# A change to a kernel

A Trainium2 kernel in raw Bass. Each change is traced through the code before it is run; then its result is given, and at the end why.

## The inputs

From the reference program:

~~~python
kernel_name = 'mk_adj_ffn_d2_adj_r2_e56d70'
~~~

The reference program's inputs, by name, type and shape:

~~~text
x: float32 [32, 256, 128]
adj: float32 [32, 256, 256]
L0_gnn_W1: float32 [5, 128, 256]
L0_gnn_b1: float32 [5, 256]
L0_gnn_W2: float32 [5, 256, 128]
L0_gnn_b2: float32 [5, 128]
L0_gnn_fusion_w: float32 [5]
L0_ffn_U_i: float32 [128, 128]
L0_ffn_V_i: float32 [128, 128]
L0_ffn_b_i: float32 [128]
L0_ffn_U_f: float32 [128, 128]
L0_ffn_V_f: float32 [128, 128]
L0_ffn_b_f: float32 [128]
L0_ffn_U_c: float32 [128, 128]
L0_ffn_V_c: float32 [128, 128]
L0_ffn_b_c: float32 [128]
L0_ffn_U_o: float32 [128, 128]
L0_ffn_V_o: float32 [128, 128]
L0_ffn_b_o: float32 [128]
L1_gnn_W: float32 [128, 128]
L1_gnn_b: float32 [128]
L1_gnn_alpha: float32 [1]
L1_ffn_gamma: float32 [128]
L1_ffn_beta: float32 [128]
L1_ffn_Wr: float32 [128, 8]
L1_ffn_br: float32 [8]
L1_ffn_W1: float32 [8, 128, 256]
L1_ffn_b1: float32 [8, 256]
L1_ffn_W2: float32 [8, 256, 128]
L1_ffn_b2: float32 [8, 128]
~~~

## The kernel

This version passes the check below. Parts that the changes do not touch are left out, as marked.

~~~python
from contextlib import ExitStack
import concourse.bass as bass
from concourse import mybir
F32 = mybir.dt.float32
F32R = mybir.dt.float32r
BF16 = mybir.dt.bfloat16
F16 = mybir.dt.float16
U32 = mybir.dt.uint32
ALU = mybir.AluOpType
ACT = mybir.ActivationFunctionType
AXX = mybir.AxisListType.X
P = 128
B, T, D = 32, 256, 128
HID = 256
E = 8
GROUPS = [list(range(25)), [0, 1, 2, 3, 4, 5, 6, 7, 8], [0, 9, 10, 11, 12, 13, 14],
          [6, 7, 8, 12, 13, 14], [3, 4, 5, 9, 10, 11]]
NG = len(GROUPS)
NN = 25
OFF = [sum(len(g) for g in GROUPS[:i]) for i in range(NG + 1)]
NP = OFF[-1]
NTILE = -(-NN * B // P)
TT = P // B
STEPS = 8
NGRP = T // STEPS
XPAD = 2
NX = XPAD + T // TT + 4
LN_EPS = 1e-5
SC = 1024.0
LAG = 3
NB2 = B // 2
C_ID = 0
C_SEL = C_ID + P
C_M5 = C_SEL + NP
C_MASK = C_M5 + NG
C_IOTA = C_MASK + 2 * NP
C_ONES = C_IOTA + E
C_SELE = C_ONES + P
C_N = C_SELE + E * P
def runs(nodes):
    out = []
    for j, n in enumerate(nodes):
        if out and out[-1][1] + out[-1][2] == n:
            out[-1][2] += 1
        else:
            out.append([j, n, 1])
    return [tuple(r) for r in out]
RUNS = [(g, j, n, k) for g in range(NG) for j, n, k in runs(GROUPS[g])]
HCHUNKS = [(0, 0, 16), (0, 16, 32)] + [(g, 0, 32) for g in range(1, NG)]
def build(nc, io):
    x_in, adj_in, out = io["x"], io["adj"], io["out"]
    with ExitStack() as ctx:
        def sb(name, shape, dt=F32, where=None):
            return (where or ctx).enter_context(nc.sbuf_tensor(name, shape, dt))
        def psum(name, shape, dt=F32, where=None):
            return (where or ctx).enter_context(nc.psum_tensor(name, shape, dt))
        def sem(name):
            return ctx.enter_context(nc.semaphore(name))
        ln_nodes_d = nc.dram_tensor("ln_nodes_d", (NTILE * P, D), F32, kind="Internal").ap()
        x2_d = nc.dram_tensor("x2_d", ((NGRP + 1) * STEPS * B, D), F32, kind="Internal").ap()
        y_d = nc.dram_tensor("y_d", ((NGRP + 1) * STEPS * B, D), F32, kind="Internal").ap()
        const = sb("const", [P, C_N])
        ident = const[:, C_ID:C_ID + P]
        ones = const[:, C_ONES:C_ONES + P]
        iota8 = const[:, C_IOTA:C_IOTA + E]
        adjT = sb("adjT", [P, B, 2, T])
# ... lines 67 to 71 left out
        NV = 2 * NG + NG + 2 + 2 * E
# ... lines 73 to 78 left out
        brow = sb("brow", [3, 4, P], BF16)
        ones3 = sb("ones3", [3, 2 * P], BF16)
        sel_e = sb("sel_e", [3 * E, E, P], BF16)
        identb = sb("identb", [P, P], BF16)
        alpha = sb("alpha", [P, 1])
# ... lines 84 to 87 left out
        with ExitStack() as rec:
            X = sb("X", [P, NX, D], where=rec)
            us = sb("us", [P, 3, P], where=rec)
            vp = [sb(f"vp{i}", [P, 3, P], BF16, where=rec) for i in range(3)]
            adjn = [sb(f"adjn{i}", [P, 2, T], where=rec) for i in range(2)]
            adjs = sb("adjs", [P, 2, T], where=rec)
            junk = sb("junk", [P, T], where=rec)
            S = sb("S", [P, 2, B, 2], where=rec)
            GC = sb("GC", [P, B, 2], where=rec)
            tanh_c = sb("tanh_c", [P, B], where=rec)
# ... lines 98 to 100 left out
            xbuf = sb("xbuf", [P, STEPS * B], where=rec)
            x2s, ys = sb("x2s", [P, 2, D], where=rec), sb("ys", [P, 2, D], where=rec)
            st_x, mv_x, rs_x = sb("st_x", [P, 2, 6], where=rec), sb("mv_x", [P, 2, 2], where=rec), sb("rs_x", [P, 2], where=rec)
# ... lines 104 to 109 left out
            V = sb("V", [P, 3, P], where=pre)
            U = sb("U", [P, 3, P], where=pre)
# ... lines 112 to 126 left out
            def carve(parts, *shape):
                n = 1
                for k in shape:
                    n *= k
                a = arena[0:parts, used[0]:used[0] + n]
                used[0] += n
                names = "abc"[:len(shape)]
                return a.rearrange(f"p ({' '.join(names)}) -> p {' '.join(names)}", **dict(zip(names[1:], shape[1:])))
            XA = carve(NN, B, D)
# ... lines 136 to 138 left out
            Z = carve(P, B, NP)
# ... lines 140 to 145 left out
            R = St[0:NN]
            O = Z
# ... lines 148 to 153 left out
        def pair(name, shape, dt=F32):
            return [sb(f"{name}{i}", shape, dt) for i in range(2)]
# ... lines 156 to 177 left out
        PB = [psum(f"pb{i}", [P, 512]) for i in range(8)]
# ... lines 179 to 187 left out
        (io_ps, g_ps, gates_ready, cell_ready, tanh_ready, h1_ready, h32_ready, h2_ready, hc_ready,
         xn_ready, xT_ps, xbuf_ready, hT_ps, x2_ready, x2_stored, y_stats, y_aggr, y_rstd, y_ready, y_stored,
         deg_ready, degs_ready, dinv_ready, diag_ready, a_scaled, aT_ps, adjT_ready, x_stats, x_aggr, x_rstd, y_vareps, x_vareps) = (
            sem(n) for n in (
            "io_ps", "g_ps", "gates_ready", "cell_ready", "tanh_ready", "h1_ready", "h32_ready", "h2_ready", "hc_ready",
            "xn_ready", "xT_ps", "xbuf_ready", "hT_ps", "x2_ready", "x2_stored", "y_stats", "y_aggr", "y_rstd",
            "y_ready", "y_stored", "deg_ready", "degs_ready", "dinv_ready", "diag_ready", "a_scaled", "aT_ps",
            "adjT_ready", "x_stats", "x_aggr", "x_rstd", "y_vareps", "x_vareps"))
        adj_loaded = [sem(f"adj_loaded{i}") for i in range(2)]
        (ht_ps, hts_ready, c_ps, x3_ready, m_stats, m_aggr, m_vareps, m_rstd, xh_ready, xhT_ps, xnT_ready, xhi_ready,
# ... lines 198 to 209 left out
        adj_v = adj_in.rearrange("b (c n) m -> n b c m", c=2)
        g_bank, io_bank = [PB[0], PB[1]], [PB[2], PB[3]]
        io_v = [p[:].rearrange("p (q n) -> p q n", q=2) for p in io_bank]
        def bc(ap, shape):
            return ap.to_broadcast(shape)
        def scan_flat(t):
            return t.rearrange("p b k -> p (b k)")
        nodes = lambda a: a[STEPS * B:, :].rearrange("(c m b) d -> m c (b d)", c=2, b=B)
        y_nodes, x2_nodes = nodes(y_d), nodes(x2_d)
        out_v = out.rearrange("b (c n) d -> n b c d", c=2)
        def iterations(eng, body):
            body(0, 0, 0)
            with eng.Fori(0, NB2 // 2 - 1) as it:
                body(it * 2 + 1, 1, it)
                body(it * 2 + 2, 0, it + 1)
            body(NB2 - 1, 1, NB2 // 2 - 1)
        CC = PB[7][:, 0:2 * B].rearrange("p (b k) -> p b k", k=2)
        block = ctx.enter_context(nc.Block())
        @block.sync
        def _(sp):
            for s in range(TT):
                sp.dma_start(X[s * B:(s + 1) * B, XPAD:XPAD + NTILE, :], x_tok[s, :, 0:NTILE, :]).then_inc(ld_x, 16)
            sp.dma_start(adj25[:], adj_in[:, 0:NN, 0:NN].rearrange("b n m -> n b m")).then_inc(ld_adj25, 16)
            sp.dma_start(const[:], io["consts"]).then_inc(ld_const, 16)
            sp.wait_ge(ln_nodes_ready, 1)
            sp.dma_start(ln_nodes_d.rearrange("(n p) d -> p n d", p=P), lnx[:]).then_inc(ln_nodes_stored, 16)
            sp.wait_ge(ln_nodes_stored, 16)
            sp.dma_start(XA, ln_nodes_d[0:NN * B, :].rearrange("(t b) d -> t b d", b=B)).then_inc(XA_loaded, 16)
            sp.dma_start(aW1[:], io["L0_gnn_W1"].rearrange("g d h -> d g h")).then_inc(ld_wa, 16)
            sp.dma_start(aW2[:], io["L0_gnn_W2"].rearrange("g (c h) d -> h g c d", c=2)).then_inc(ld_wa, 16)
            for s in range(TT):
                sp.dma_start(X[s * B:(s + 1) * B, XPAD + NTILE:XPAD + T // TT, :], x_tok[s, :, NTILE:, :]).then_inc(ld_x, 16)
            for i in range(2):
                sp.dma_start(adjn[i][:], adj_v[:, i]).then_inc(adj_loaded[i], 16)
            def group(G, k, more):
                sp.wait_ge(x2_ready, G + 1)
                sp.dma_start(x2_v[:, bass.ds(G * 2, 2), :], x2s[:]).then_inc(x2_stored, 16)
                sp.wait_ge(y_ready, G + 1)
                sp.dma_start(y_v[:, bass.ds(G * 2, 2), :], ys[:]).then_inc(y_stored, 16)
                if more:
                    sp.wait_ge(a_scaled, G + 1)
                    sp.dma_start(adjn[k][:], adj_v[:, bass.ds(G + 2, 1)].rearrange("n o c m -> n (o c) m")).then_inc(adj_loaded[k], 16)
            with sp.Fori(0, NGRP // 2 - 1) as it:
                for k in range(2):
                    group(it * 2 + k, k, True)
            for k in range(2):
                group(NGRP - 2 + k, k, False)
            group(NGRP, 0, False)
            sp.wait_ge(x2_stored, 16 * (NGRP + 1) + 1)
            sp.wait_ge(y_stored, 16 * (NGRP + 1) + 1)
            def load(f, par):
                sp.dma_start(yr[par][:], y_nodes[:, :, bass.ds(f * (2 * D), 2 * D)]).then_inc(cd_loaded[par], 16)
                sp.dma_start(x2r[par][:], x2_nodes[:, :, bass.ds(f * (2 * D), 2 * D)]).then_inc(cd_loaded[par], 16)
            def store(o, par):
                sp.wait_ge(out_ready, o + 1)
                sp.dma_start(out_v[:, bass.ds(o * 2, 2)], outb[par][:]).then_inc(out_stored[par], 16)
            def iteration(j, par, h):
                if not (isinstance(j, int) and j == NB2 - 1):
                    if not isinstance(j, int) or j + 2 < NB2:
                        sp.wait_ge(ht_ps, j + 1)
                        sp.wait_ge(x3_ready, j + 1)
                        load(j + 2, par)
                if not isinstance(j, int) or j > 0:
                    store(j - 1, 1 - par)
            sp.wait_ge(adjT_ready, 2 * NGRP)
            for f in range(2):
                load(f, f)
            iteration(0, 0, 0)
            with sp.Fori(0, NB2 // 2 - 2) as it:
                iteration(it * 2 + 1, 1, it)
                iteration(it * 2 + 2, 0, it + 1)
# ... lines 281 to 284 left out
            for par in range(2):
                sp.wait_ge(out_stored[par], 16 * NB2 // 2 + 1)
        @block.gpsimd
        def _(pool):
            count = [0]
            def link(ins):
                count[0] += 1
                ins.then_inc(pool_chain, 1)
                pool.wait_ge(pool_chain, count[0])
# ... lines 294 to 310 left out
            tp.memset(h2[:], 0.0).then_inc(h2_ready, 1)
            tp.memset(x2s[:, 0, 0:1], 0.0).then_inc(x2_stored, 1)
            tp.memset(ys[:, 0, 0:1], 0.0).then_inc(y_stored, 1)
            tp.memset(X[:, 0:XPAD, :], 0.0).then_inc(state_ready, 1)
            tp.memset(X[:, XPAD + T // TT:, :], 0.0).then_inc(state_ready, 1)
# ... lines 316 to 338 left out
            link(tp.tensor_copy(ones3[:, P:2 * P], ones[0:3, :]))
            tp.tensor_copy(identb[:], ident).then_inc(setup_ready, 1)
            pool.wait_ge(ld_wb, 16 * len(experts))
            link(tp.tensor_copy(b2p[:, 0, :], b2st[:]))
# ... lines 343 to 352 left out
            def y_power(G):
                pool.wait_ge(y_aggr, G + 1)
                pw(ve_y[:], mv_y[:, :, 1], eps2[:], ALU.add).then_inc(y_vareps, 1)
                pool.wait_ge(y_vareps, G + 1)
                pw(rs_y[:], ve_y[:], mhalf[:], ALU.pow).then_inc(y_rstd, 1)
            with pool.Fori(0, NGRP // 2) as it:
                for k in range(2):
                    G = it * 2 + k
                    pool.wait_ge(degs_ready, G + 1)
                    pw(dinv[:], degs[:], mhalf[:], ALU.pow)
                    pw(sdiag[:], degs[:], bc(alpha[:, 0:1], [P, 2]), ALU.mult).then_inc(dinv_ready, 1)
                    y_power(G)
                    pool.wait_ge(x_aggr, G + 1)
# ... lines 366 to 375 left out
            def m_power(f):
                pool.wait_ge(m_aggr, f + 1)
                pw(ve_m[:], mv_m[:, :, 1], eps4[:], ALU.add).then_inc(m_vareps, 1)
                pool.wait_ge(m_vareps, f + 1)
                pw(rs_m[:], ve_m[:], half4[:], ALU.pow).then_inc(m_rstd, 1)
            def keep_x3(f, par, fh):
                pool.wait_ge(out_stored[par], fh * 16 + 1)
                pw(outb[par][:], x3[par][:], bc(ones[:, 0:1].unsqueeze(2).unsqueeze(3), [P, 2, 2, D]), ALU.mult).then_inc(x3_copied, 1)
# ... lines 384 to 391 left out
        def _(pe):
# ... lines 393 to 396 left out
            for c in range(2):
                for b in range(16):
                    m = tr(PB[c][0:NN, b * NN:(b + 1) * NN], A1[:, c * 16 + b, :], ident[0:NN, 0:NN])
                m.then_inc(adjT25_ps, 1)
            pe.wait_ge(Dg_ready, 1)
            for c in range(4):
                mm(PB[2 + c][:, 0:8 * NP], ones[0:NN, :], scan_flat(Dg[:, 8 * c:8 * c + 8, :]), start=True, stop=True).then_inc(dbc_ps, 1)
            pe.wait_ge(ld_small, 16 * 10)
            tr(PB[6][:, 0:P], gw[:], ident)
            tr(PB[6][:, P:P + NV], vrows[:], ident[0:NV, 0:NV]).then_inc(gwT_ps, 1)
            pe.wait_ge(Apk_ready, len(RUNS))
            for c in range(2):
                if c == 1:
                    pe.wait_ge(gwT_sb, 1)
                for i in range(8):
                    q = 8 * c + i
                    m = mm(PB[7 - c][0:2 * NP, i * NP:(i + 1) * NP], scan_flat(Apk[:, 2 * q:2 * q + 2, :]), const[0:NN, C_SEL:C_SEL + NP], start=(i == 0), stop=True, skip_group_check=True)
                m.then_inc(bp_ps, 1)
            pe.wait_ge(XA_loaded, 16)
            for c in range(4):
# ... lines 417 to 419 left out
                for i in range(8):
                    b = 8 * c + i
                    m = mm(PB[c][:, i * NP:(i + 1) * NP], XA[:, b, :], R[:, b, :], start=(i == 0), stop=True, skip_group_check=True)
                m.then_inc(z_ps, 1)
            pe.wait_ge(ld_wa, 32)
# ... lines 425 to 427 left out
            for i in range(2 * len(HCHUNKS)):
# ... lines 429 to 431 left out
                n = len(GROUPS[g])
                mm(hb[i % 4][:, 0:(b1 - b0) * n], aW1[:, g, (i % 2) * P:(i % 2 + 1) * P], Z[:, b0:b1, OFF[g]:OFF[g + 1]], start=True, stop=True).then_inc(h_ps, 1)
            for i, (g, b0, b1) in enumerate(HCHUNKS):
                pe.wait_ge(h_act, i + 1)
# ... lines 436 to 439 left out
                for c in range(2):
                    m = mm(PB[2 + i % 2][:, 0:(b1 - b0) * n], aW2[:, g, c, :], Hh[:, c, b0:b1, OFF[g]:OFF[g + 1]], start=(c == 0), stop=(c == 1))
                m.then_inc(s_ps, 1)
            pe.wait_ge(s_ready, len(HCHUNKS))
            for c in range(4):
                for i in range(4):
                    q = 4 * c + i
                    m = tr(hb[c][0:2 * NP, i * P:(i + 1) * P], scan_flat(St[:, 2 * q:2 * q + 2, :]), ident)
                m.then_inc(sp_ps, 1)
            pe.wait_ge(bd_ready, 2)
            for c in range(4):
                pe.wait_ge(sp_ready, c + 1)
                bank = (PB[2], PB[3], PB[6], PB[7])[c]
                for i in range(4):
                    q = 4 * c + i
                    m = mm(bank[:, i * 2 * NP:(i + 1) * 2 * NP], Sp[:, q, :], scan_flat(Bd[:, q, :, :]), start=(i == 0), stop=True, skip_group_check=True)
                m.then_inc(z2_ps, 1)
            pe.wait_ge(fused_ready, 1)
            for i in range(NTILE):
                m = tr(PB[4 + i // 4][:, (i % 4) * P:(i % 4 + 1) * P], fused[:, i * TT:(i + 1) * TT, :].rearrange("p t b -> p (t b)"), ident)
                if i in (3, NTILE - 1):
                    m.then_inc(f_ps, 1)
            def x_transpose():
                for i in range(2):
                    m = tr(PB[4][:, i * P:(i + 1) * P], xn[:, i, :], ident)
                m.then_inc(xT_ps, 1)
            def x_gate(k, q):
                o = g_bank[k][:, 0:STEPS * B] if q == 2 else io_v[k][:, q, :]
                mm(o, us[:, q, :], xbuf[:], start=(q != 1), stop=False, skip_group_check=True)
            def biases(k):
                for q in range(3):
                    o = g_bank[k][:, 0:STEPS * B] if q == 2 else io_v[k][:, q, :]
                    mm(o, brow[:, q, :], ones3[:], start=False, stop=False, skip_group_check=True)
            pe.wait_ge(x1_ready, 2)
            pe.wait_ge(xn_ready, 1)
            x_transpose()
            pe.wait_ge(setup_ready, 1)
            pe.wait_ge(xbuf_ready, 1)
            for q in (0, 1, 2):
                x_gate(0, q)
            biases(0)
            pe.wait_ge(state_ready, 3)
            with pe.Fori(0, NGRP // 4) as it:
                for q4 in range(4):
                    G, k = it * 4 + q4, q4 % 2
                    for s in range(STEPS):
                        t = it * (4 * STEPS) + (q4 * STEPS + s)
                        cols = slice(s * B, (s + 1) * B)
                        def gate(q, p, h):
                            o = g_bank[k][:, cols] if q == 2 else io_v[k][:, q, cols]
                            return mm(o, vp[p][:, q, :], h[:], start=False, stop=True, skip_group_check=True)
                        pe.wait_ge(h1_ready, t + 1)
                        for q in (0, 1, 2):
                            for p in range(3):
                                gate(q, p, h1)
                        pe.wait_ge(h2_ready, t + 1)
                        for q in (0, 1):
                            for p in range(2):
                                m = gate(q, p, h2)
                        m.then_inc(io_ps, 1)
                        for p in range(2):
                            m = gate(2, p, h2)
                        m.then_inc(g_ps, 1)
                        if s == 0:
                            for i in range(2):
                                m = tr(PB[5][:, i * P:(i + 1) * P], hs[1 - k][:, i * P:(i + 1) * P], ident)
                            m.then_inc(hT_ps, 1)
                        if s == 1:
                            pe.wait_ge(xn_ready, G + 2)
                            x_transpose()
                        if s in (3, 4, 5):
                            if s == 3:
                                pe.wait_ge(xbuf_ready, G + 2)
                            x_gate(1 - k, s - 3)
                        if s == 7:
                            biases(1 - k)
                        if s == 6:
                            pe.wait_ge(a_scaled, G + 1)
                            for c in range(2):
                                for n in range(2):
                                    m = tr(PB[6][:, c * T + n * P:c * T + (n + 1) * P], adjs[:, n, c * P:(c + 1) * P], ident)
                            m.then_inc(aT_ps, 1)
            pe.wait_ge(h2_ready, T + 1)
            for i in range(2):
                m = tr(PB[5][:, i * P:(i + 1) * P], hs[1][:, i * P:(i + 1) * P], ident)
            m.then_inc(hT_ps, 1)
            H = [[PB[0], PB[1]], [PB[2], PB[3]]]
            yT_b, wbc_b, fa, fb = PB[4], PB[5], PB[6], PB[7]
            def aggregate(f, par, fh):
                pe.wait_ge(cd_loaded[par], fh * 32 + 32)
                for bb in range(2):
                    for c in range(2):
                        m = mm(fa[:, bb * T:(bb + 1) * T], yr[par][:, c, bb * D:(bb + 1) * D],
                               adjT[:, bass.ds(f * 2 + bb, 1), c, :].rearrange("p o n -> p (o n)"),
                               start=(bb == 0 and c == 0), stop=(c == 1), skip_group_check=True)
                m.then_inc(ht_ps, 1)
            def project(f):
                for i in range(4):
                    mm(fb[:, i * P:(i + 1) * P], ones3[:, 0:P], brow[:, 3, :], start=(i == 0), stop=False, skip_group_check=True)
                pe.wait_ge(hts_ready, f + 1)
                for i in range(4):
                    m = mm(fb[:, i * P:(i + 1) * P], hts[:, i * P:(i + 1) * P], gnn_wT[:], start=False, stop=True, skip_group_check=True)
                m.then_inc(c_ps, 1)
            def normed_transpose(f):
                pe.wait_ge(xh_ready, f + 1)
                for i in range(4):
                    m = tr(fa[:, i * P:(i + 1) * P], xh[:, i, :], ident)
                m.then_inc(xhT_ps, 1)
            def logits(f):
                pe.wait_ge(xnT_ready, f + 1)
                for i in range(4):
                    m = mm(fb[:, i * E:(i + 1) * E], xnT[:, i * P:(i + 1) * P], wr[:], start=(i == 0), stop=True, skip_group_check=True)
                m.then_inc(logits_ps, 1)
            def weights_transpose(f):
                pe.wait_ge(wp_ready, f + 1)
                for i in range(4):
                    m = mm(fb[0:3 * E, i * P:(i + 1) * P], wp[:, i, :, :].rearrange("p k e -> p (k e)"), identb[:], start=(i == 0), stop=True, skip_group_check=True)
                m.then_inc(wT_ps, 1)
            def layer1(n, e, par):
                if n is not None:
                    pe.wait_ge(gelu_ready, n)
                for c in range(2):
                    for k, (w, x) in enumerate(((w1hi, xhi), (w1lo, xhi), (w1hi, xlo))):
                        m = mm(H[e % 2][c][:], w[:, e, c * P:(c + 1) * P], x[par][:], start=(k == 0), stop=(k == 2))
                m.then_inc(l1_ps, 1)
            def weight_rows(n, e, par):
                if n is not None:
                    pe.wait_ge(gw_ready, n)
                mm(wbc_b[:], sel_e[:, e, :], wT[par][:], start=True, stop=True).then_inc(wbc_ps, 1)
            def layer2(n, e, par):
                if e == 0:
                    for i in range(3):
                        mm(yT_b[:], b2p[:, i, :], wT[par][:], start=(i == 0), stop=False, skip_group_check=True)
                pe.wait_ge(glo_ready, n + 1)
                k = 0
                for c in range(2):
                    for w, g in ((w2hi, ghi), (w2lo, ghi), (w2hi, glo)):
                        k += 1
                        m = mm(yT_b[:], w[:, e, c, :], g[e % 4][:, c, :], start=False, stop=(e == E - 1 and k == 6), skip_group_check=True)
                m.then_inc(l2_ps, 1)
            def out_transpose(o):
                pe.wait_ge(yT_ready, o + 1)
                for i in range(4):
                    m = tr(fb[:, i * P:(i + 1) * P], yTs[:, i * P:(i + 1) * P], ident)
                m.then_inc(yo_ps, 1)
            pe.wait_ge(adjT_ready, 2 * NGRP)
            pe.wait_ge(x2_ready, NGRP + 1)
            aggregate(0, 0, 0)
# ... lines 588 to 630 left out
        def _(act):
            av = nc.scalar.activation
            bsrc = ("L0_ffn_b_i", "L0_ffn_b_o", "L0_ffn_b_c", "L1_gnn_b")
            small = [(V[:, q, :], io[n]) for q, n in enumerate(("L0_ffn_V_i", "L0_ffn_V_o", "L0_ffn_V_c"))]
# ... lines 635 to 638 left out
            more = [(fw[:], io["L0_gnn_fusion_w"].partition_broadcast(P)),
# ... lines 640 to 644 left out
                    (gw[:], io["L1_gnn_W"]),
                    (alpha[:], io["L1_gnn_alpha"].partition_broadcast(P)),
                    (wr[:], io["L1_ffn_Wr"]),
                    (br[:], io["L1_ffn_br"].partition_broadcast(P))]
            for dst, src in more:
                act.dma_start(dst, src).then_inc(ld_small, 16)
            act.wait_ge(dgs_ready, 1)
            av(dgr[:], dgs[:], ACT.Sqrt).then_inc(dgr_ready, 1)
            act.wait_ge(exp_in, 1)
            av(fe[:], fw[:], ACT.Exp, bias=fmax[:, 0:1], accum_out=fs[:]).then_inc(exp_out, 1)
            for c in range(4):
                act.wait_ge(dbc_ps, c + 1)
                av(scan_flat(Dbc[:, 8 * c:8 * c + 8, :]), PB[2 + c][:, 0:8 * NP], ACT.Copy).then_inc(dbc_sb, 1)
            act.wait_ge(gwT_ps, 1)
            av(gnn_wT[:], PB[6][:, 0:P], ACT.Copy)
            av(vcols[:], PB[6][:, P:P + NV], ACT.Copy).then_inc(gwT_sb, 1)
            act.wait_ge(gwT_sb, 1)
            act.wait_ge(ld_wb, 16 * 6)
            av(w1hi[:], wst[:].rearrange("p (e h) -> p e h", e=E), ACT.Copy).then_inc(whi_ready, 1)
            av(w2hi[:], w2st[:], ACT.Copy).then_inc(whi_ready, 1)
            hb = [PB[4], PB[5], PB[0], PB[1]]
            for i in range(0, 2 * len(HCHUNKS), 2):
                g, b0, b1 = HCHUNKS[i // 2]
                n = len(GROUPS[g])
                act.wait_ge(h_ps, i + 1)
                av(Hh[:, 0, b0:b1, OFF[g]:OFF[g + 1]], hb[i % 4][:, 0:(b1 - b0) * n].rearrange("p (b n) -> p b n", n=n),
                   ACT.Relu, bias=ab1[:, g, 0:1]).then_inc(h_act, 1)
            for c in range(4):
                act.wait_ge(sp_ps, c + 1)
                av(Sp[:, 4 * c:4 * c + 4, :].rearrange("p q d -> p (q d)"), hb[c][0:2 * NP, :], ACT.Copy).then_inc(sp_ready, 1)
            act.wait_ge(z2_ready, 4)
            act.wait_ge(gate_ready, 1)
            for g in range(NG):
                n = len(GROUPS[g])
                dst = fused[:, 0:NN, :].rearrange("p t b -> p b t") if g == 0 else O[:, :, OFF[g]:OFF[g + 1]]
                av(dst, Z2[:, :, OFF[g]:OFF[g + 1]], ACT.Relu, scale=gwt[:, g:g + 1], bias=gb2[:, g:g + 1]).then_inc(relu_ready, 1)
            def x_evacuate():
                return av(xbuf[:], PB[4][:, 0:STEPS * B], ACT.Copy)
            act.wait_ge(xT_ps, 1)
            x_evacuate().then_inc(xbuf_ready, 1)
            act.wait_ge(state_ready, 3)
            act.wait_ge(split_ready, 1)
            with act.Fori(0, NGRP // 4) as it:
                for q4 in range(4):
                    G, k = it * 4 + q4, q4 % 2
                    for s in range(STEPS):
                        t = it * (4 * STEPS) + (q4 * STEPS + s)
                        cols = slice(s * B, (s + 1) * B)
                        act.wait_ge(io_ps, t + 1)
                        av(S[:, :, :, 1], io_v[k][:, :, cols], ACT.Sigmoid, scale=1 / SC)
                        act.wait_ge(g_ps, t + 1)
                        av(GC[:, :, 0], g_bank[k][:, cols], ACT.Tanh, scale=1 / SC).then_inc(gates_ready, 1)
                        act.wait_ge(cell_ready, t + 1)
                        av(tanh_c[:], CC[:, :, 1], ACT.Tanh).then_inc(tanh_ready, 1)
                        if s == 0:
                            act.wait_ge(adj_loaded[k], it * 32 + (q4 // 2 * 16 + 16))
                            av(junk[:], adjn[k][:, 0, :], ACT.Copy, accum_out=deg[:, 0:1])
                        if s == 2:
                            act.wait_ge(xT_ps, G + 2)
                            x_evacuate().then_inc(xbuf_ready, 1)
                        if s == 1:
                            av(junk[:], adjn[k][:, 1, :], ACT.Copy, accum_out=deg[:, 1:2]).then_inc(deg_ready, 1)
                        if s in (6, 7):
                            c = s - 6
                            act.wait_ge(aT_ps, G + 1)
                            av(junk[:, 0:1], ident[:, 0:1], ACT.Copy)
                            av(adjT[:, bass.ds(G, 1), c, :].rearrange("p o n -> p (o n)"), PB[6][:, c * T:(c + 1) * T], ACT.Copy,
                               scale=dinv[:, c:c + 1]).then_inc(adjT_ready, 1)
            def aggregate_evacuate(f):
                act.wait_ge(ht_ps, f + 1)
                av(hts[:], PB[6][:], ACT.Copy).then_inc(hts_ready, 1)
            def scaled_evacuate(f, par):
                act.wait_ge(xhT_ps, f + 1)
                av(xnT[:], PB[6][:], ACT.Identity, scale=gamma, bias=beta).then_inc(xnT_ready, 1)
                av(xhi[par][:], PB[6][:], ACT.Identity, scale=gamma, bias=beta).then_inc(xhi_ready, 1)
            def router_tanh(f):
                act.wait_ge(dif_ready, f + 1)
                av(th[:], dif[:], ACT.Tanh, scale=0.5).then_inc(th_ready, 1)
            def weights_evacuate(f, par):
                act.wait_ge(wT_ps, f + 1)
                av(wT[par][:], PB[7][0:3 * E, :], ACT.Copy).then_inc(wT_ready, 1)
            def upper_half(n, e, ring=True):
                if ring:
                    act.wait_ge(l2_ps, n - 3)
                act.wait_ge(gw_ready, n + 1)
                av(ghi[e % 4][:], Gw[e % 2][:], ACT.Copy).then_inc(ghi_ready, 1)
            def y_evacuate(o):
                act.wait_ge(l2_ps, o * E + E)
                av(yTs[:], PB[4][:], ACT.Copy).then_inc(yT_ready, 1)
            aggregate_evacuate(0)
            scaled_evacuate(0, 0)
            router_tanh(0)
            weights_evacuate(0, 0)
            def iteration(j, par, h):
                first, last = (isinstance(j, int) and j == q for q in (0, NB2 - 1))
                f, fpar = j + 1, 1 - par
                for e in range(E):
# ... lines 742 to 745 left out
                    for c in range(2):
                        a = av(Gl[e % 2][:, c, :], PB[2 * (e % 2) + c][:], ACT.Gelu, bias=eb1[:, e, c:c + 1])
                    a.then_inc(gelu_ready, 1)
                    if not (first and e < 1):
# ... lines 750 to 763 left out
        def _(dve):
            v = nc.vector
            count = [0]
            def link(ins):
                count[0] += 1
                ins.then_inc(chain, 1)
                dve.wait_ge(chain, count[0])
            dve.wait_ge(ld_x, 16 * TT)
            for i in range(NTILE):
                ins = v.bn_stats(st_a[:, i, :], X[:, XPAD + i, :])
            link(ins)
            for i in range(NTILE):
# ... lines 776 to 778 left out
            for i in range(NTILE):
                ins = v.tensor_scalar(lnx[:, i, :], X[:, XPAD + i, :], mv_a[:, i, 0:1], rs_a[:, i:i + 1], ALU.subtract, ALU.mult)
            ins.then_inc(ln_nodes_ready, 1)
            dve.wait_ge(ld_adj25, 16)
# ... lines 783 to 811 left out
            link(v.tensor_reduce(fmax[:], fw[:], AXX, ALU.max))
            v.tensor_scalar(fmax[:], fmax[:], -1.0, None, ALU.mult).then_inc(exp_in, 1)
            for c in range(2):
                dve.wait_ge(bp_ps, c + 1)
# ... lines 816 to 824 left out
            dve.wait_ge(whi_ready, 1)
            v.tensor_tensor(w1lo[:], wst[:].rearrange("p (e h) -> p e h", e=E), w1hi[:].bitcast(F32), ALU.subtract)
            dve.wait_ge(gwT_sb, 1)
            hb = [PB[4], PB[5], PB[0], PB[1]]
# ... lines 829 to 839 left out
            dve.wait_ge(whi_ready, 2)
            v.tensor_tensor(w2lo[:], w2st[:], w2hi[:].bitcast(F32), ALU.subtract)
            dve.wait_ge(exp_out, 1)
            link(v.reciprocal(fr[:], fs[:]))
            link(v.tensor_scalar(gwt[:], fe[:], fr[:, 0:1], None, ALU.mult))
            v.tensor_tensor(gb2[:], gwt[:], ab2, ALU.mult).then_inc(gate_ready, 1)
            v.tensor_scalar(alpha[:], alpha[:], 1e-10, None, ALU.max)
            for c in range(4):
                dve.wait_ge(z2_ps, c + 1)
# ... lines 849 to 861 left out
            for G in range(2):
                dve.wait_ge(x1_ready, 1)
                for i in range(2):
                    ins = v.bn_stats(st_x[:, i, :], X[:, XPAD + 2 * G + i, :])
                link(ins)
                for i in range(2):
                    ins = v.bn_aggr(mv_x[:, i, :], st_x[:, i, :])
                ins.then_inc(var_first, 1)
                dve.wait_ge((rstd_first, x_rstd)[G], 1)
                if G == 0:
                    for i in range(2):
                        ins = v.tensor_scalar(xn[:, i, :], X[:, XPAD + i, :], mv_x[:, i, 0:1], rs_x[:, i:i + 1], ALU.subtract, ALU.mult)
                    ins.then_inc(xn_ready, 1)
                    dve.wait_ge(xn_ready, 1)
            dve.wait_ge(x1_ready, 2)
            dve.wait_ge(ld_x, 32 * TT)
            dve.wait_ge(state_ready, 3)
            dve.wait_ge(tiny_ready, 3)
            dve.wait_ge(xT_ps, 1)
            def y_norm(G):
                for i in range(2):
                    ins = v.tensor_scalar(ys[:, i, :], x2s[:, i, :], mv_y[:, i, 0:1], rs_y[:, i:i + 1], ALU.subtract, ALU.mult)
                ins.then_inc(y_ready, 1)
            def h_scaled_add(G, i):
                return v.scalar_tensor_tensor(out=x2s[:, i, :], in0=PB[5][:, i * P:(i + 1) * P], scalar=1 / SC,
                                              in1=X[:, bass.ds(G * 2 + i, 1), :].rearrange("p o d -> p (o d)"), op0=ALU.mult, op1=ALU.add)
            def fill(G, k, s, it):
                def x_tile(i):
                    return X[:, bass.ds(G * 2 + (4 + i), 1), :].rearrange("p o d -> p (o d)")
                if s == 0:
                    dve.wait_ge(x_rstd, G + 1)
                    for i in range(2):
                        ins = v.tensor_scalar(xn[:, i, :], x_tile(i), mv_x[:, i, 0:1], rs_x[:, i:i + 1], ALU.subtract, ALU.mult)
                    ins.then_inc(xn_ready, 1)
                if s == 1:
                    dve.wait_ge(hT_ps, G + 1)
                    dve.wait_ge(x2_stored, G * 16 + 1)
                    h_scaled_add(G, 0)
                    h_scaled_add(G, 1).then_inc(x2_ready, 1)
                if s == 2:
                    dve.wait_ge(deg_ready, G + 1)
                    v.scalar_tensor_tensor(out=degs[:], in0=deg[:], scalar=0.0, in1=deg[:], op0=ALU.is_equal, op1=ALU.add).then_inc(degs_ready, 1)
                    dve.wait_ge(x2_ready, G + 1)
                    for i in range(2):
                        ins = v.bn_stats(st_y[:, i, :], x2s[:, i, :])
                    ins.then_inc(y_stats, 1)
                if s in (3, 4):
                    c = s - 3
                    if s == 3:
                        dve.wait_ge(y_stats, G + 1)
                        dve.wait_ge(dinv_ready, G + 1)
                    a = adjn[k][:, c, c * P:(c + 1) * P]
                    ins = v.scalar_tensor_tensor(out=a, in0=ident, scalar=sdiag[:, c:c + 1], in1=a, op0=ALU.mult, op1=ALU.add)
                    if s == 4:
                        ins.then_inc(diag_ready, 1)
                if s == 3:
                    for i in range(2):
                        ins = v.bn_aggr(mv_y[:, i, :], st_y[:, i, :])
                    ins.then_inc(y_aggr, 1)
                if s == 4:
                    dve.wait_ge(y_stored, G * 16 + 1)
                    dve.wait_ge(y_rstd, G + 1)
                    y_norm(G)
                if s == 5:
                    dve.wait_ge(diag_ready, G + 1)
                    for c in range(2):
                        ins = v.tensor_scalar(adjs[:, c, :], adjn[k][:, c, :], dinv[:, c:c + 1], None, ALU.mult)
                    ins.then_inc(a_scaled, 1)
                if s == 6:
                    for i in range(2):
                        ins = v.bn_stats(st_x[:, i, :], x_tile(i + 2))
                    ins.then_inc(x_stats, 1)
                if s == 7:
                    dve.wait_ge(x_stats, G + 1)
                    v.memset(tick[:, 0:1], 0.0)
                    for i in range(2):
                        ins = v.bn_aggr(mv_x[:, i, :], st_x[:, i, :])
                    ins.then_inc(x_aggr, 1)
            with dve.Fori(0, NGRP // 4) as it:
                for q4 in range(4):
                    G, k = it * 4 + q4, q4 % 2
                    for s in range(STEPS):
                        t = it * (4 * STEPS) + (q4 * STEPS + s)
                        cols = slice(s * B, (s + 1) * B)
                        dve.wait_ge(hc_ready, t + 1)
                        dve.wait_ge(gates_ready, t + 2)
                        v.tensor_tensor_scan(scan_flat(CC), scan_flat(S[:, 0]), scan_flat(GC[:]), 0.0, ALU.mult, ALU.add).then_inc(cell_ready, 1)
                        dve.wait_ge(tanh_ready, t + 1)
                        v.scalar_tensor_tensor(out=h1[:], in0=S[:, 1, :, 1], scalar=SC, in1=tanh_c[:], op0=ALU.mult, op1=ALU.mult).then_inc(h1_ready, 1)
                        v.scalar_tensor_tensor(out=hs[k][:, cols], in0=S[:, 1, :, 1], scalar=SC, in1=tanh_c[:], op0=ALU.mult, op1=ALU.mult).then_inc(h32_ready, 1)
                        dve.wait_ge(h32_ready, t + 1)
                        v.tensor_tensor(h2[:], hs[k][:, cols], h1[:], ALU.subtract).then_inc(h2_ready, 1)
                        v.scalar_tensor_tensor(out=GC[:, :, 1], in0=hs[k][:, cols], scalar=1 / SC, in1=CC[:, :, 1], op0=ALU.mult, op1=ALU.mult).then_inc(hc_ready, 1)
                        fill(G, k, s, it)
# ... lines 956 to 960 left out
            for i in range(2):
                ins = v.bn_stats(st_y[:, i, :], x2s[:, i, :])
            link(ins)
            for i in range(2):
                ins = v.bn_aggr(mv_y[:, i, :], st_y[:, i, :])
            ins.then_inc(y_aggr, 1)
            dve.wait_ge(y_rstd, NGRP + 1)
            dve.wait_ge(y_stored, NGRP * 16 + 1)
            y_norm(NGRP)
            ROUTER_LINKS = 11
            def residual(f, par, fh):
                dve.wait_ge(cd_loaded[par], fh * 32 + 32)
                if not isinstance(f, int) or f >= 2:
                    dve.wait_ge(x3_copied, f - 1)
                dve.wait_ge(c_ps, f + 1)
                v.tensor_tensor(x3[par][:], PB[7][:].rearrange("p (b c d) -> p b c d", b=2, c=2),
                                x2r[par][:].rearrange("p c (b d) -> p b c d", b=2), ALU.add).then_inc(x3_ready, 1)
            def statistics(f, par):
                dve.wait_ge(x3_ready, f + 1)
                v.memset(tick_m[:], 0.0)
                for i in range(4):
                    ins = v.bn_stats(st_m[:, i, :], x3[par][:, i // 2, i % 2, :])
                ins.then_inc(m_stats, 1)
                dve.wait_ge(m_stats, f + 1)
                v.memset(tick_m[:], 0.0)
                for i in range(4):
                    ins = v.bn_aggr(mv_m[:, i, :], st_m[:, i, :])
                ins.then_inc(m_aggr, 1)
            def normalise(f, par):
                dve.wait_ge(m_rstd, f + 1)
                for i in range(4):
                    ins = v.tensor_scalar(xh[:, i, :], x3[par][:, i // 2, i % 2, :], mv_m[:, i, 0:1], rs_m[:, i:i + 1], ALU.subtract, ALU.mult)
                ins.then_inc(xh_ready, 1)
            def halves(f, par):
                dve.wait_ge(xhi_ready, f + 1)
                v.tensor_tensor(xlo[par][:], xnT[:], xhi[par][:].bitcast(F32), ALU.subtract).then_inc(xlo_ready, 1)
            def route(f, part):
                done = [0 if part == 0 else 4]
                def rlink(ins):
                    done[0] += 1
                    ins.then_inc(router_chain, 1)
                    dve.wait_ge(router_chain, f * ROUTER_LINKS + done[0])
                if part == 0:
# ... lines 1004 to 1008 left out
                    rlink(ins)
                    v.tensor_tensor(dif[:], top[:, :, 0], top[:, :, 1], ALU.subtract).then_inc(dif_ready, 1)
                    for i in range(4):
                        ins = v.max_index(top_i[:, i, :], top[:, i, :], lg[:, i, :])
# ... lines 1013 to 1027 left out
            def weighted(n, e, ring):
                if ring:
                    dve.wait_ge(glo_ready, n - 1)
                dve.wait_ge(wbc_ps, n + 1)
                dve.wait_ge(gelu_ready, n + 1)
                v.tensor_tensor(Gw[e % 2][:], Gl[e % 2][:], bc(PB[5][:].unsqueeze(1), [P, 2, 4 * P]), ALU.mult).then_inc(gw_ready, 1)
            def lower_half(n, e):
                dve.wait_ge(ghi_ready, n + 1)
                v.tensor_tensor(glo[e % 4][:], Gw[e % 2][:], ghi[e % 4][:].bitcast(F32), ALU.subtract).then_inc(glo_ready, 1)
            def out_add(o, par, oh):
                dve.wait_ge(x3_copied, o + 1)
                dve.wait_ge(yo_ps, o + 1)
                v.tensor_tensor(outb[par][:], PB[7][:].rearrange("p (b c d) -> p b c d", b=2, c=2), outb[par][:], ALU.add).then_inc(out_ready, 1)
# ... lines 1041 to 1088 left out
_INS = ["x", "adj", "L0_gnn_W1", "L0_gnn_b1", "L0_gnn_W2", "L0_gnn_b2", "L0_gnn_fusion_w",
# ... lines 1090 to 1092 left out
def kernel(**inputs):
    import numpy as np
    import concourse.bacc as bacc
    from concourse.bass_utils import run_bass_kernel_spmd
    nc = bacc.Bacc("TRN2", target_bir_lowering=False, num_devices=1)
    arrays = {f"in_{n}": np.ascontiguousarray(inputs[n]) for n in _INS}
    arrays["in_consts"] = constants()
    io = {n[3:]: nc.dram_tensor(n, a.shape, F32, kind="ExternalInput").ap() for n, a in arrays.items()}
    io["out"] = nc.dram_tensor("out", (B, T, D), F32, kind="ExternalOutput").ap()
    build(nc, io)
    return run_bass_kernel_spmd(nc, [arrays], core_ids=[0]).results[0]["out"]
~~~

## The check

Each version is built for the chip and then run in the instruction-level simulator with its race detector on. The run must end, and the outputs must be finite and agree with the reference within bounds. A version can fail by a data race, a semaphore race, a deadlock, NaN or inf, wrong values, a read of memory that it has not written, or a refusal by the build. The simulator fills memory that was never written with NaN and refuses most reads of bytes that still belong to an earlier tile.

## Change 1, to the kernel above

~~~diff
--- before.py
+++ after.py
@@ -247,7 +247,7 @@
                 sp.wait_ge(y_ready, G + 1)
                 sp.dma_start(y_v[:, bass.ds(G * 2, 2), :], ys[:]).then_inc(y_stored, 16)
                 if more:
-                    sp.wait_ge(a_scaled, G + 1)
+                    sp.wait_ge(a_scaled, G * 2 + 2)
                     sp.dma_start(adjn[k][:], adj_v[:, bass.ds(G + 2, 1)].rearrange("n o c m -> n (o c) m")).then_inc(adj_loaded[k], 16)
             with sp.Fori(0, NGRP // 2 - 1) as it:
                 for k in range(2):
@@ -463,21 +463,21 @@
                 for i in range(2):
                     m = tr(PB[4][:, i * P:(i + 1) * P], xn[:, i, :], ident)
                 m.then_inc(xT_ps, 1)
-            def x_gate(k, q):
-                o = g_bank[k][:, 0:STEPS * B] if q == 2 else io_v[k][:, q, :]
-                mm(o, us[:, q, :], xbuf[:], start=(q != 1), stop=False, skip_group_check=True)
             def biases(k):
                 for q in range(3):
                     o = g_bank[k][:, 0:STEPS * B] if q == 2 else io_v[k][:, q, :]
-                    mm(o, brow[:, q, :], ones3[:], start=False, stop=False, skip_group_check=True)
+                    mm(o, brow[:, q, :], ones3[:], start=(q != 1), stop=False, skip_group_check=True)
+            def x_gate(k, q):
+                o = g_bank[k][:, 0:STEPS * B] if q == 2 else io_v[k][:, q, :]
+                mm(o, us[:, q, :], xbuf[:], start=False, stop=False, skip_group_check=True)
             pe.wait_ge(x1_ready, 2)
             pe.wait_ge(xn_ready, 1)
             x_transpose()
             pe.wait_ge(setup_ready, 1)
             pe.wait_ge(xbuf_ready, 1)
+            biases(0)
             for q in (0, 1, 2):
                 x_gate(0, q)
-            biases(0)
             pe.wait_ge(state_ready, 3)
             with pe.Fori(0, NGRP // 4) as it:
                 for q4 in range(4):
@@ -511,13 +511,13 @@
                             if s == 3:
                                 pe.wait_ge(xbuf_ready, G + 2)
                             x_gate(1 - k, s - 3)
-                        if s == 7:
+                        if s == 2:
                             biases(1 - k)
-                        if s == 6:
-                            pe.wait_ge(a_scaled, G + 1)
+                        if s in (6, 7):
+                            n = s - 6
+                            pe.wait_ge(a_scaled, G * 2 + (n + 1))
                             for c in range(2):
-                                for n in range(2):
-                                    m = tr(PB[6][:, c * T + n * P:c * T + (n + 1) * P], adjs[:, n, c * P:(c + 1) * P], ident)
+                                m = tr(PB[5 - n][:, (2 + c) * P:(3 + c) * P], adjs[:, n, c * P:(c + 1) * P], ident)
                             m.then_inc(aT_ps, 1)
             pe.wait_ge(h2_ready, T + 1)
             for i in range(2):
@@ -684,6 +684,7 @@
             x_evacuate().then_inc(xbuf_ready, 1)
             act.wait_ge(state_ready, 3)
             act.wait_ge(split_ready, 1)
+            av(tanh_c[:], alpha[:, 0:1].to_broadcast([P, B]), ACT.Sigmoid)
             with act.Fori(0, NGRP // 4) as it:
                 for q4 in range(4):
                     G, k = it * 4 + q4, q4 % 2
@@ -705,11 +706,13 @@
                         if s == 1:
                             av(junk[:], adjn[k][:, 1, :], ACT.Copy, accum_out=deg[:, 1:2]).then_inc(deg_ready, 1)
                         if s in (6, 7):
-                            c = s - 6
-                            act.wait_ge(aT_ps, G + 1)
+                            n = s - 6
+                            act.wait_ge(aT_ps, G * 2 + (n + 1))
                             av(junk[:, 0:1], ident[:, 0:1], ACT.Copy)
-                            av(adjT[:, bass.ds(G, 1), c, :].rearrange("p o n -> p (o n)"), PB[6][:, c * T:(c + 1) * T], ACT.Copy,
-                               scale=dinv[:, c:c + 1]).then_inc(adjT_ready, 1)
+                            for c in range(2):
+                                a = av(adjT[:, bass.ds(G, 1), c, n * P:(n + 1) * P].rearrange("p o n -> p (o n)"), PB[5 - n][:, (2 + c) * P:(3 + c) * P], ACT.Copy,
+                                       scale=dinv[:, c:c + 1])
+                            a.then_inc(adjT_ready, 1)
             def aggregate_evacuate(f):
                 act.wait_ge(ht_ps, f + 1)
                 av(hts[:], PB[6][:], ACT.Copy).then_inc(hts_ready, 1)
@@ -878,10 +881,11 @@
             dve.wait_ge(state_ready, 3)
             dve.wait_ge(tiny_ready, 3)
             dve.wait_ge(xT_ps, 1)
+            def y_norm_tile(i):
+                return v.tensor_scalar(ys[:, i, :], x2s[:, i, :], mv_y[:, i, 0:1], rs_y[:, i:i + 1], ALU.subtract, ALU.mult)
             def y_norm(G):
-                for i in range(2):
-                    ins = v.tensor_scalar(ys[:, i, :], x2s[:, i, :], mv_y[:, i, 0:1], rs_y[:, i:i + 1], ALU.subtract, ALU.mult)
-                ins.then_inc(y_ready, 1)
+                y_norm_tile(0)
+                y_norm_tile(1).then_inc(y_ready, 1)
             def h_scaled_add(G, i):
                 return v.scalar_tensor_tensor(out=x2s[:, i, :], in0=PB[5][:, i * P:(i + 1) * P], scalar=1 / SC,
                                               in1=X[:, bass.ds(G * 2 + i, 1), :].rearrange("p o d -> p (o d)"), op0=ALU.mult, op1=ALU.add)
@@ -898,6 +902,7 @@
                     dve.wait_ge(x2_stored, G * 16 + 1)
                     h_scaled_add(G, 0)
                     h_scaled_add(G, 1).then_inc(x2_ready, 1)
+                    v.bn_stats(st_x[:, 0, :], x_tile(2))
                 if s == 2:
                     dve.wait_ge(deg_ready, G + 1)
                     v.scalar_tensor_tensor(out=degs[:], in0=deg[:], scalar=0.0, in1=deg[:], op0=ALU.is_equal, op1=ALU.add).then_inc(degs_ready, 1)
@@ -921,16 +926,15 @@
                 if s == 4:
                     dve.wait_ge(y_stored, G * 16 + 1)
                     dve.wait_ge(y_rstd, G + 1)
-                    y_norm(G)
+                    y_norm_tile(0)
                 if s == 5:
+                    y_norm_tile(1).then_inc(y_ready, 1)
                     dve.wait_ge(diag_ready, G + 1)
-                    for c in range(2):
-                        ins = v.tensor_scalar(adjs[:, c, :], adjn[k][:, c, :], dinv[:, c:c + 1], None, ALU.mult)
-                    ins.then_inc(a_scaled, 1)
+                if s in (5, 6):
+                    c = s - 5
+                    v.tensor_scalar(adjs[:, c, :], adjn[k][:, c, :], dinv[:, c:c + 1], None, ALU.mult).then_inc(a_scaled, 1)
                 if s == 6:
-                    for i in range(2):
-                        ins = v.bn_stats(st_x[:, i, :], x_tile(i + 2))
-                    ins.then_inc(x_stats, 1)
+                    v.bn_stats(st_x[:, 1, :], x_tile(3)).then_inc(x_stats, 1)
                 if s == 7:
                     dve.wait_ge(x_stats, G + 1)
                     v.memset(tick[:, 0:1], 0.0)
~~~

### Trace

1. Hunks in order.
- SP: the wait before the `adjn[k]` reload becomes `a_scaled >= G*2+2`.
- PE: `biases` takes `start=(q != 1)`, `x_gate` takes `start=False`; `biases(0)` moves ahead of `x_gate(0, q)`. Banks PB[0..3].
- PE loop: `biases(1-k)` moves from s=7 to s=2; the adjacency transposes split over s=6,7 into PB[5] and PB[4], columns 256:512; `aT_ps` gains 2 per group.
- ACT: a new Sigmoid before the loop reads `alpha` and writes `tanh_c`.
- ACT loop: waits `aT_ps >= 2G+n+1`; two copies out of `PB[5-n]` into `adjT`.
- DVE: `y_norm` split into tiles; `bn_stats(st_x[:,0])` moves to s=1; y tiles at s=4,5; `adjs` halves at s=5,6, each incrementing `a_scaled`; `bn_stats(st_x[:,1])` stays at s=6.

2. Semaphore counts. `a_scaled` gains 1 at s=5 and 1 at s=6: group 0 gives 1, 2; group 15 gives 31, 32; group 31 gives 63, 64. SP waits 2, 32, and 60 for G=29, the last group with `more`. PE waits 2G+1 at s=6 and 2G+2 at s=7. `aT_ps` follows the same numbers and ACT waits on them. `adjT_ready` gains one per n, total 64 = `2 * NGRP`, which equals both later waits. `y_ready` and `x_stats` stay at one per group.

3. Does the loop deadlock? PE at s=7 waits for the DVE write in fill s=6, which follows DVE step 6. That step needs only PE matmuls of step 6. ACT at s=7 waits `aT_ps >= 2G+2` after its own tanh of step 7; PE reaches that transpose after the gates of step 7, needing `h2_ready >= t+1` from step 6. SP's wait for `y_ready` is met at s=5. No cycle forms.

4. Bias matmuls at s=2 with `start`. Is bank 1-k still read? ACT's last reads of `io_v[1-k]` and `g_bank[1-k]` are at s=7 of group G-1. The chain `gates_ready` → scan → `h1_ready` → `pe.wait_ge(h1_ready, t + 1)` at s=0 orders them first. Flags: q=0 clears the io bank and writes columns 0:256; q=1 without start finds the bits of 256:512 clear and overwrites; q=2 clears the g bank. `x_gate` at s=3,4,5 then adds, and the gates of the next group add. The Trainium skill, page "PSUM — Partial Sum Buffer", gives exactly this idiom: first flag on the first matmul in the bank, disjoint columns after. The sums are unchanged. Before the loop `brow` and `ones3` are still read behind `pe.wait_ge(setup_ready, 1)`.

5. PB[5] columns 256:512 (bytes 1024 to 2047). PE writes at s=6, ACT reads at s=6. Other users: PE's h transpose at s=0 and DVE's `h_scaled_add` at s=1. DVE's read at s=1 precedes `a_scaled >= 2G+1`, incremented later on DVE, which PE awaits. Can PE's s=0 write of group G+1 overlap ACT's s=6 copies? PE s=0 waits `h1_ready >= 8G+9`, which needs `tanh_ready` of step 7, issued on ACT after the copies. Ordered.

6. PB[4] columns 256:512. PE writes at s=7, ACT reads at s=7. ACT's `x_evacuate` at s=2 is behind `xbuf_ready >= G+2`, awaited by PE at s=3. PE's next `x_transpose` is at s=1 of G+1, behind `h1_ready` of step s=0, which needs ACT's tanh issued after the s=7 copies. After the loop, G=31: PE writes PB[5] (last ACT read at s=6, covered by `h2_ready >= T + 1`), then waits `adjT_ready >= 64` before anything touches PB[4]. No bank conflict appears.

7. Indices. The old layout put block (n, c) at `adjT[:, G, c, n*P:(n+1)*P]`, scaled by `dinv[:, c]`. The new code transposes `adjs[:, n, c*P:(c+1)*P]` to column (2+c)*P and copies it to the same destination with the same scale. `dinv` is rewritten by Pool after `degs_ready >= G+2`, which needs `deg_ready` from ACT s=1 of G+1, later than the copies. `adjs[:, 1]` is rewritten at s=6 of G+1, long after PE's s=7 read by way of `io_ps`.

8. `bn_stats(st_x[:, 0, :], x_tile(2))` at s=1. `x_tile(2)` equals the old `x_tile(i + 2)` for i=0; at G=31 the index is 68, below NX = 70. Is the previous `bn_aggr` read of `st_x` finished? It runs at s=7 of G-1 and increments `x_aggr`; fill s=0 waits `x_rstd >= G+1`, fed from Pool behind `x_aggr`, with the exact Pool lines left out. It is in any case earlier than instructions whose semaphores DVE awaits in step 1 (`h32_ready`). The reader at s=7 waits `x_stats`, incremented by the later `bn_stats`.

9. `y_norm_tile(1)` at s=5. The waits `y_stored` and `y_rstd` at s=4 still precede it. `mv_y` and `rs_y` are next rewritten at s=3 of G+1 and behind `y_aggr >= G+2`. The `diag_ready` wait stays ahead of both `adjs` halves. This closes.

10. The new Sigmoid, output side. `tanh_c` is next written by ACT's Tanh in step 0, behind `cell_ready >= 1`, which follows `gates_ready` incremented by a later ACT instruction. SBUF operands with a step-0 free dimension are already used through `bc`; the Trainium skill does not say whether ScalarE refuses one.

11. The new Sigmoid, input side. Writers of `alpha`: the ACT-queue DMA on `ld_small`, and DVE's `v.tensor_scalar(alpha[:], alpha[:], 1e-10, None, ALU.max)`, which carries no increment. What orders ACT's read after it? The DVE write comes directly after `.then_inc(gate_ready, 1)`, so `act.wait_ge(gate_ready, 1)` does not cover it. DVE then runs `for c in range(4): dve.wait_ge(z2_ps, c + 1)`, a later loop whose body is left out; ACT's `z2_ready >= 4` corresponds to it, but that is not printed. A printed chain exists: DVE's `ins.then_inc(xn_ready, 1)` in the G=0 block is later on DVE than the `alpha` write; `pe.wait_ge(xn_ready, 1)` precedes `x_transpose`, which increments `xT_ps`; `act.wait_ge(xT_ps, 1)` precedes the Sigmoid. The `link(ins)` before it waits on a later DVE instruction, and the Vector queue is strict FIFO by the PSUM page. The read therefore follows both the clamp and the DMA that DVE consumed. No later writer of `alpha` is printed; Pool only reads it. The value is finite and is overwritten before use.

12. ACT neighbours. The two copies at s=6,7 write disjoint `adjT` columns; the `junk` copy is unchanged. No space is added. PB[6] loses its loop users and no wait depended on them except `adjT_ready`, which is kept.

13. Weighing. Counts agree on first, middle and last trips, the accumulation flags hold, and both shared banks are ordered through the step chain. The riskiest new access is ACT's read of `alpha`, closed by `act.wait_ge(xT_ps, 1)` through `xn_ready`; next is PB[4] at s=7 against `x_transpose` at s=1, closed by `pe.wait_ge(h1_ready, t + 1)`. The residual risks are a same-engine ordering flagged by the detector and register pressure from new wait expressions. The version is expected to pass.

Verdict before the run: it passes the check (chance of passing: 77 in 100).

### Result

The version passed the check. It also gave the right result on a Trainium2 chip.

## Why change 1 passed

A near version failed with a data race:

~~~text
PsumBankConflict: PSUM bank conflict (core 0): PE WRITE(pb6) and the earlier Activation READ(pb6) both use PSUM bank 6, partitions 0-31, and nothing orders them: the earlier instruction is Activation instruction #74 and engine PE is only synchronized with Activation instructions through #71.
Prior Instruction I-2295 : ACT Activation out=[dt.float32@adjT_set:R[Activation_tmp_2293][[16384, 128], [1, 128]]] in=[dt.float32@pb6_set+256:[[512, 128], [1, 128]], 0, dt.float32@dinv_set+1:[[2, 128], [1, 1]], 0] func=ActivationFunctionType.Copy  update:S[adjT_ready]++1
[cut]
~~~

From that version to this one:

~~~diff
--- before.py
+++ after.py
@@ -518,5 +518,5 @@
                             pe.wait_ge(a_scaled, G * 2 + (n + 1))
                             for c in range(2):
-                                m = tr(PB[6][:, c * T + n * P:c * T + (n + 1) * P], adjs[:, n, c * P:(c + 1) * P], ident)
+                                m = tr(PB[5 - n][:, (2 + c) * P:(3 + c) * P], adjs[:, n, c * P:(c + 1) * P], ident)
                             m.then_inc(aT_ps, 1)
             pe.wait_ge(h2_ready, T + 1)
@@ -711,5 +711,5 @@
                             av(junk[:, 0:1], ident[:, 0:1], ACT.Copy)
                             for c in range(2):
-                                a = av(adjT[:, bass.ds(G, 1), c, n * P:(n + 1) * P].rearrange("p o n -> p (o n)"), PB[6][:, c * T + n * P:c * T + (n + 1) * P], ACT.Copy,
+                                a = av(adjT[:, bass.ds(G, 1), c, n * P:(n + 1) * P].rearrange("p o n -> p (o n)"), PB[5 - n][:, (2 + c) * P:(3 + c) * P], ACT.Copy,
                                        scale=dinv[:, c:c + 1])
                             a.then_inc(adjT_ready, 1)
~~~

Splitting the adjacency transposes over s=6 and s=7 was the riskiest part. In the near version both halves use `PB[6]`. ACT copies half n=0 out at s=6 behind `aT_ps >= G * 2 + (n + 1)`. PE writes half n=1, its next write to `PB[6]` after those copies, at s=7 behind `h1_ready`, `h2_ready` and `a_scaled`. These reach back only to ACT's tanh of step 6, issued before the copies. The message fits: the read is Activation #74, `pb6_set+256` with `dinv_set+1` (n=0, c=1), and PE is synchronized through #71.

The columns are disjoint. The Trainium skill, page "PSUM — Partial Sum Buffer", states the deciding rule: two engines on one bank and quadrant collide even at different addresses.

`PB[5 - n][:, (2 + c) * P:(3 + c) * P]` gives each half its own bank. PE returns to PB[5] at s=0 and to PB[4] at s=1 of the next group, behind `pe.wait_ge(h1_ready, t + 1)`. That needs a `tanh_ready` that ACT issues after the copies. Earlier readers are closed too: DVE's `h_scaled_add` precedes `a_scaled`, and `x_evacuate` precedes `xbuf_ready >= G + 2`, awaited at s=3. The original kernel was safe on `PB[6]` because all four transposes preceded one `aT_ps` increment. The near version on a chip: not run.

The trace in hindsight. Steps 5 and 6 decided it: they closed PB[5] and PB[4] through the chain from `tanh_ready` to `h1_ready`, though without naming the same-bank conflict that the separate banks avoid.

The index in step 8 holds: at G=31 `x_tile(2)` reads 62 + 6 = 68 and `x_tile(3)` reads 69, both below NX = 70. Step 12 is false in saying that only `adjT_ready` depended on the loop users of `PB[6]`: ACT's wait on `aT_ps` depended on them too, and it is kept with doubled counts. 

Of the two grounds in step 8, the one through `x_rstd` rested on left-out Pool lines; the one through `h32_ready` is printed. The runs settle the doubts on ScalarE's broadcast read of `alpha`, on register pressure and on a same-engine flag from the detector.

To carry over. When a batch of PE writes to PSUM and its evacuation are split over two steps, check whether the second write shares a bank with the first half's reader, whatever the columns. Follow PE's waits back to see whether they reach that read itself, or a compute instruction or drain issued on the reader's engine after it.
